# A change to a kernel

A Trainium2 kernel in raw Bass. Each change is traced through the code before it is run; then its result is given, and at the end why.

## The inputs

The reference program's inputs, by name, type and shape:

~~~text
L0_attn_x: float32 [4, 2048, 512]
L0_attn_ocr_context: float32 [4, 1024, 512]
L0_attn_Wq: float32 [512, 512]
L0_attn_bq: float32 [512]
L0_attn_Wk: float32 [512, 512]
L0_attn_bk: float32 [512]
L0_attn_Wv: float32 [512, 512]
L0_attn_bv: float32 [512]
L0_attn_Wo: float32 [512, 512]
L0_attn_bo: float32 [512]
L0_attn_ocr_bias: float32 [512]
L0_ffn_weight: float32 [512, 512]
L0_ffn_bias: float32 [512]
~~~

## The kernel

This version passes the check below. Parts that the changes do not touch are left out, as marked.

~~~python
import itertools
import math
from contextlib import ExitStack
import concourse.bass as bass
from concourse import mybir
F32 = mybir.dt.float32
F32R = mybir.dt.float32r
FP8 = mybir.dt.float8e4
ALU = mybir.AluOpType
ACT = mybir.ActivationFunctionType
AX = mybir.AxisListType
P = 128
D = 512
KB = D // P
B, S = 4, 2048
CH = 512
TT = CH // P
NCH = B * S // CH
QC = S // CH
HD = 32
HG = 4
NHG = D // (HG * HD)
NG = NHG * B
KT = S // P
SCALE = 1.0 / math.sqrt(HD)
BAND_R, BAND_V = 2, 0.1
EPS = 1e-5
FP6_MAX, QBLK, Q_EPS = 7.5, 32, 1e-30
NB = D // QBLK
GRID = 64.0
def at_least(eng, sem, value):
    if isinstance(value, int) and value <= 0:
        return
    eng.wait_ge(sem, value)
def f32(ap):
    return ap.bitcast(F32)
def build(nc, x, wq, wk, wv, wo, bq, bk, bv, bo, ocr_bias, ffn_w, ffn_b, out):
    x_ch = x.rearrange("(c t p) d -> c p t d", t=TT, p=P)
    out_ch = out.rearrange("(c t p) d -> c p t d", t=TT, p=P)
    def dram(name, shape):
        return nc.dram_tensor(name, shape, F32, kind="Internal").ap()
# ... lines 42 to 50 left out
    ctx = ExitStack()
    with ctx:
        def sem(name):
            return ctx.enter_context(nc.semaphore(name))
        ident = ctx.enter_context(nc.sbuf_tensor("ident", [P, P], F32))
        band_f = ctx.enter_context(nc.sbuf_tensor("band_f", [P, P + 2 * BAND_R], F32))
# ... lines 57 to 60 left out
def blocks(ap):
    return ap.rearrange("p t (b k) -> p t b k", k=QBLK)
# ... lines 63 to 73 left out
LN_STEPS = TT + 6
def project(nc, sem, ident, band_f, x_ch, wq, wk, wv, wo, bq, bk, bv, bo, ocr_bias, ffn_w,
# ... lines 76 to 88 left out
    NP = 3 * KB
    RING = 4
    ctx = ExitStack()
    with ctx:
        def sb(name, shape, dt=F32):
            return ctx.enter_context(nc.sbuf_tensor(name, shape, dt))
# ... lines 95 to 110 left out
        ps_t = ctx.enter_context(nc.psum_tensor("ps_t", [P, KB, CH], F32))
        ps_p = ctx.enter_context(nc.psum_tensor("ps_p", [P, RING, CH], F32))
        block = ctx.enter_context(nc.Block())
        @block.gpsimd
        def _(pool):
            nc.gpsimd.memset(ident[:], 0.0).then_inc(consts, 1)
            nc.gpsimd.memset(band_f[:], math.exp(BAND_V)).then_inc(consts, 1)
            nc.gpsimd.memset(eps[:], EPS).then_inc(consts, 1)
            pool.wait_ge(consts, 3)
            nc.gpsimd.affine_select(out=ident[:], in_=ident[:], compare_op=ALU.not_equal, fill=1.0, base=0,
                                    pattern=[[-1, P]], channel_multiplier=1).then_inc(consts, 1)
            nc.gpsimd.affine_select(out=band_f[:], in_=band_f[:], compare_op=ALU.is_ge, fill=1.0, base=0,
                                    pattern=[[1, P + 2 * BAND_R]], channel_multiplier=-1).then_inc(consts, 1)
            pool.wait_ge(consts, 5)
            nc.gpsimd.affine_select(out=band_f[:], in_=band_f[:], compare_op=ALU.is_ge, fill=1.0, base=2 * BAND_R,
                                    pattern=[[-1, P + 2 * BAND_R]], channel_multiplier=1).then_inc(consts, 1)
            def add_bias(c):
                pool.wait_ge(x_loaded, 16 * c + 16)
                at_least(pool, xb_out, 16 * c)
                nc.gpsimd.tensor_tensor(xb[:], xin[:], bo_row[:].unsqueeze(1).to_broadcast([P, TT, D]),
                                        ALU.add).then_inc(xb_ready, 1)
            pool.wait_ge(bo_loaded, 16)
            add_bias(0)
            add_bias(1)
            pool.wait_ge(wo_hi_done, 1)
            nc.gpsimd.tensor_tensor(wo_lo[:], wo_raw, f32(wo_hi[:]), ALU.subtract).then_inc(wo_split, 1)
            with pool.Fori(2, NCH) as c:
                add_bias(c)
        @block.sync
        def _(sp):
            sp.dma_start(xin[:], x_ch[0]).then_inc(x_loaded, 16)
            for n, w in enumerate((wq, wk, wv)):
                sp.dma_start(w_raw[:, n], w.rearrange("(k p) n -> p k n", p=P)).then_inc(w_loaded[n], 16)
                if n > 0:
                    continue
                for m, b in enumerate((bq, bk, ocr_bias)):
                    sp.dma_start(bias[:, m, :], b).then_inc(b_loaded, 16)
                sp.dma_start(bv_row[:], bv.partition_broadcast(P)).then_inc(b_loaded, 16)
                sp.dma_start(bo_row[:], bo.partition_broadcast(P)).then_inc(bo_loaded, 16)
            def store_xb(c):
                sp.wait_ge(xb_ready, c + 1)
                sp.dma_start(xb_d[c], xb[:]).then_inc(xb_out, 16)
            def load_x(c):
                store_xb(c - 1)
                sp.wait_ge(xhat_ready, TT * c)
                sp.dma_start(xin[:], x_ch[c]).then_inc(x_loaded, 16)
            def chunk(c, more, first=False):
                for n in range(2 * NHG):
                    if n == 0 and first:
                        sp.wait_ge(w_split, 1)
                        sp.dma_start(fw, ffn_w.rearrange("(t p) k -> p t k", p=P)).then_inc(fw_loaded, 16)
                    if n == 3 and first:
                        sp.wait_ge(w_split, 2)
                        sp.dma_start(wo_raw, wo.rearrange("(k p) n -> p k n", p=P)).then_inc(wo_loaded, 16)
                    if n == 2 * NHG - 2 and more:
                        load_x(c + 2)
                    hi_d, lo_d = (q_hi_d, q_lo_d) if n < NHG else (k_hi_d, k_lo_d)
                    sp.wait_ge(bank_free, RING + NP * c + n + 1)
                    sp.dma_start(hi_d[n % NHG * NCH + c], f32(s_hi[:, n % RING])).then_inc(part_out[n % RING], 16)
                    sp.dma_start(lo_d[n % NHG * NCH + c], f32(s_lo[:, n % RING])).then_inc(part_out[n % RING], 16)
                sp.wait_ge(bank_free, RING + NP * c + NP)
                for g in range(NHG):
                    sp.dma_start(v_d[g * NCH + c].rearrange("t p d -> p t d"),
                                 v_st[:, :, g * P:(g + 1) * P]).then_inc(v_out, 16)
                if first:
                    sp.wait_ge(wd_lo_done, KB)
                    sp.dma_start(wd_hi_d, f32(wd_hi[:])).then_inc(late_out, 16)
                    sp.dma_start(wd_lo_d, f32(wd_lo[:])).then_inc(late_out, 16)
                    sp.wait_ge(wo_split, 1)
                    sp.dma_start(wo_hi_d, f32(wo_hi[:])).then_inc(late_out, 16)
                    sp.dma_start(wo_lo_d, f32(wo_lo[:])).then_inc(late_out, 16)
            load_x(1)
            chunk(0, True, True)
            with sp.Fori(1, NCH - 2) as c:
                chunk(c, True)
            chunk(NCH - 2, False)
            store_xb(NCH - 1)
            chunk(NCH - 1, False)
            sp.wait_ge(late_out, 64)
            sp.wait_ge(xb_out, 16 * NCH)
            for s in part_out:
                sp.wait_ge(s, 64 * NCH)
            sp.wait_ge(v_out, 16 * NHG * NCH)
        @block.vector
        def _(v):
            v.sem_inc(bank_free, RING)
            def moments(c):
                v.wait_ge(x_loaded, 16 * c + 16)
                for t in range(TT):
                    nc.vector.bn_stats(stats[:, t, :], xin[:, t, :]).then_inc(ln_steps, 1)
                ln_variance(nc, v, ln_steps, LN_STEPS * c + TT, stats, mom)
# ... lines 202 to 209 left out
            def split_w(n):
                v.wait_ge(w_hi_done, n + 1)
                nc.vector.tensor_tensor(w_lo[:, n], w_raw[:, n], f32(w_hi[:, n]), ALU.subtract).then_inc(w_split, 1)
            def fw_scales():
                v.wait_ge(fw_loaded, 16)
                nc.vector.tensor_reduce(peak[:], blocks(fw), AX.X, ALU.max, apply_absolute_value=True).then_inc(fw_quant, 1)
                v.wait_ge(fw_quant, 1)
                nc.vector.tensor_scalar(qs[:], peak[:], GRID / FP6_MAX, GRID * Q_EPS, ALU.mult, ALU.max).then_inc(fw_quant, 1)
                v.wait_ge(fw_quant, 2)
                nc.vector.reciprocal(qr[:], qs[:]).then_inc(fw_quant, 1)
            def fw_round():
                v.wait_ge(fw_quant, 3)
                nc.vector.tensor_tensor(blocks(fw_q[:]), blocks(fw), qr[:].unsqueeze(3).to_broadcast([P, TT, NB, QBLK]),
                                        ALU.mult, saturate=False).then_inc(fw_quant, 1)
            def fw_scale_back():
                v.wait_ge(fw_quant, 4)
                nc.vector.tensor_tensor(blocks(fw_d[:]), blocks(fw_q[:]), qs[:].unsqueeze(3).to_broadcast([P, TT, NB, QBLK]),
                                        ALU.mult).then_inc(fw_quant, 1)
            def fw_parts():
                for k in range(KB):
                    v.wait_ge(wd_hi_done, k + 1)
                    nc.vector.tensor_tensor(wd_lo[:, k, :], ps_t[:, k, :], f32(wd_hi[:, k, :]),
                                            ALU.subtract).then_inc(wd_lo_done, 1)
            def chunk(c, more, split_w=lambda n: None, first=False):
# ... lines 234 to 238 left out
                for n in range(2 * NHG):
# ... lines 240 to 250 left out
                    nc.vector.scalar_tensor_tensor(
                        out=s_lo[:, n % RING], in0=ps_p[:, n % RING], scalar=bias[:, n // NHG, n % NHG:n % NHG + 1],
                        in1=f32(s_hi[:, n % RING]), op0=ALU.add, op1=ALU.subtract).then_inc(bank_free, 1)
                at_least(v, v_out, 16 * NHG * c)
                for t in range(TT):
                    if t == 0 and first:
# ... lines 257 to 269 left out
        @block.scalar
        def _(act):
            def std_of(c):
                act.wait_ge(ln_steps, LN_STEPS * c + LN_STEPS)
                nc.scalar.activation(std[:], mom[:, 3, :], ACT.Sqrt, bias=eps[:], scale=1.0 / D).then_inc(std_ready, 1)
            def split_w(n):
                act.wait_ge(w_loaded[n], 16)
                nc.scalar.activation(w_hi[:, n], w_raw[:, n], ACT.Copy).then_inc(w_hi_done, 1)
            def chunk(c, more, split_w=lambda n: None, first=False):
                split_w(0)
                for k in range(KB):
                    act.wait_ge(turned, KB * c + k + 1)
                    if k == 0:
                        at_least(act, proj_done, NP * c)
                    nc.scalar.activation(x_hi[:, k, :], ps_t[:, k, :], ACT.Copy).then_inc(xt_hi, 1)
                for n in range(2 * NHG):
                    if n in (1, 5):
                        split_w(n // 4 + 1)
                    if n == 3 and more:
                        std_of(c + 1)
                    act.wait_ge(proj_done, NP * c + n + 1)
                    at_least(act, part_out[n % RING], 64 * c + 32 * (n // RING))
                    nc.scalar.activation(s_hi[:, n % RING], ps_p[:, n % RING], ACT.Identity,
                                         bias=bias[:, n // NHG, n % NHG:n % NHG + 1]).then_inc(part_hi, 1)
                if first:
                    act.wait_ge(wo_loaded, 16)
                    nc.scalar.activation(wo_hi[:], wo_raw, ACT.Copy).then_inc(wo_hi_done, 1)
                    for k in range(KB):
                        act.wait_ge(wd_turned, k + 1)
                        nc.scalar.activation(wd_hi[:, k, :], ps_t[:, k, :], ACT.Copy).then_inc(wd_hi_done, 1)
            act.wait_ge(consts, 6)
            std_of(0)
            act.wait_ge(bias_ready, 1)
            chunk(0, True, split_w, True)
            with act.Fori(1, NCH - 1) as c:
                chunk(c, True)
            chunk(NCH - 1, False)
        @block.tensor
        def _(pe):
            def turn(c):
                pe.wait_ge(xhat_ready, TT * c + TT)
                if not isinstance(c, int):
                    pe.wait_ge(wd_lo_done, KB)
                for k in range(KB):
                    for t in range(TT):
                        last = nc.tensor.transpose(ps_t[:, k, t * P:(t + 1) * P], xhat[:, t, k * P:(k + 1) * P], ident[:])
                    last.then_inc(turned, 1)
            def turn_weights():
                pe.wait_ge(fw_quant, 5)
                for k in range(KB):
                    for t in range(TT):
                        last = nc.tensor.transpose(ps_t[:, k, t * P:(t + 1) * P], fw_d[:, t, k * P:(k + 1) * P], ident[:])
                    last.then_inc(wd_turned, 1)
            def products(c, n):
                if n % 4 == 0:
                    pe.wait_ge(w_split, n // 4 + 1)
                pe.wait_ge(bank_free, NP * c + n + 1)
                for k in range(KB):
                    if n == 0:
                        pe.wait_ge(xt_lo, KB * c + k + 1)
                    if n < 2 * NHG:
                        w, cols = n // NHG, slice(n % NHG * P, n % NHG * P + P)
                        terms = ((w_hi[:, w, k, cols], x_hi[:, k, :]), (w_hi[:, w, k, cols], x_lo[:, k, :]),
                                 (w_lo[:, w, k, cols], x_hi[:, k, :]))
                    else:
                        toks = slice(n % TT * P, n % TT * P + P)
                        terms = ((x_hi[:, k, toks], w_hi[:, 2, k, :]), (x_hi[:, k, toks], w_lo[:, 2, k, :]),
                                 (x_lo[:, k, toks], w_hi[:, 2, k, :]))
                    for j, (lhs, rhs) in enumerate(terms):
                        last = nc.tensor.matmul(ps_p[:, n % RING], lhs, rhs, start=(k == 0 and j == 0),
                                                stop=(k == KB - 1 and j == 2))
                last.then_inc(proj_done, 1)
            pe.wait_ge(consts, 6)
            turn(0)
            for n in range(NP):
                if n == 10:
                    turn_weights()
                products(0, n)
            with pe.Fori(1, NCH) as c:
                turn(c)
                for n in range(NP):
                    products(c, n)
def attend(nc, sem, ident, band_f, q_hi_d, q_lo_d, k_hi_d, k_lo_d, v_d, o_hi_d, o_lo_d, sum_d, rec_d):
    NU = NG * QC
    ST = NU * KT
    NM = ST // 2
    LEAD = 4
    ROWS = 3 * HD
    RING_S, RING_M = 3, 3
    MAXES = HG * TT * QC
    TURN_AFTER = 8
    SLOTS = 8
    PAIRS = KT // 2
    MERGES = PAIRS // 2 - 1
    SUM_AT = (4, 6)
    NDEN = HG * CH // P
    q_loaded = [sem(f"q_loaded{i}") for i in range(QC)]
    k_loaded = [sem(f"k_loaded{i}") for i in range(QC)]
    v_loaded = [sem(f"v_loaded{i}") for i in range(QC)]
    ones_set, max_scored, max_taken, max_row, shift_loaded = (
        sem("ones_set"), sem("max_scored"), sem("max_taken"), sem("max_row"), sem("shift_loaded"))
    scored, p_ready, banded, paired = sem("scored"), sem("p_ready"), sem("banded"), sem("paired")
    merged = [sem(f"merged{i}") for i in range(2)]
    pv_done, sum_done, o_copied, sum_copied, o_out, sum_out = (
        sem("pv_done"), sem("sum_done"), sem("o_copied"), sem("sum_copied"), sem("o_out"), sem("sum_out"))
    den_loaded, den_inverted, rec_out, rec_loaded = (
        sem("den_loaded"), sem("den_inverted"), sem("rec_out"), sem("rec_loaded"))
    o_scaled, o_hi_done, o_split = sem("o_scaled"), sem("o_hi_done"), sem("o_split")
    def near(s):
        u, kt = s // KT % QC, s % KT
        first, last = kt * P - BAND_R - u * CH, kt * P + P + BAND_R - u * CH
        a, b = max(first, 0), min(last, CH)
        return (a, b, a - first) if a < b else None
    bands_to = list(itertools.accumulate(int(near(s) is not None) for s in range(ST)))
    def max_seq(unit, j):
        return MAXES * unit + j + (unit - 1 + (j >= TURN_AFTER) if unit else 0)
    def turn_seq(unit):
        return MAXES * (unit + 1) + unit + (TURN_AFTER if unit < NU - 1 else 0)
    def max_at(s, m):
        at = HG * (s + KT + LEAD) + m
        return at // MAXES, at % MAXES
    def merges_to(m):
        return MERGES * (m // PAIRS) + m % PAIRS // 2
    ctx = ExitStack()
    with ctx:
        def sb(name, shape, dt=F32):
            return ctx.enter_context(nc.sbuf_tensor(name, shape, dt))
        q_st = sb("q_st", [P, QC, HG, CH], F32R)
        k_st = sb("k_st", [P, 2, QC, HG, CH], F32R)
        v_sb = sb("v_sb", [P, KT, P])
        p_sb = sb("p_sb", [P, SLOTS, HG, CH])
        acc = sb("acc", [P, 2, 2, HG, CH])
        ones = sb("ones", [P, HD])
        o_lo, o_hi = sb("o_lo", [P, CH], F32R), sb("o_hi", [P, CH], F32R)
        o_st, sum_st, rec_b = f32(o_lo[:]), f32(o_hi[:]), f32(o_hi[:])
        den, rec = sb("den", [P, NDEN]), sb("rec", [P, NDEN])
        part_max = sb("part_max", [P, 2, HG * TT, QC])
        neg_max = sb("neg_max", [P, HG * TT])
        shift = sb("shift", [HG * TT, P], F32R)
        ps_s = ctx.enter_context(nc.psum_tensor("ps_s", [P, RING_S, CH], F32))
        ps_m = ctx.enter_context(nc.psum_tensor("ps_m", [P, RING_M, CH], F32))
        ps_o = ctx.enter_context(nc.psum_tensor("ps_o", [P, CH], F32))
        ps_d = ctx.enter_context(nc.psum_tensor("ps_d", [P, CH], F32))
        block = ctx.enter_context(nc.Block())
        @block.sync
        def _(sp):
            def load_q(g, u):
                for r, part in enumerate((q_hi_d, q_hi_d, q_lo_d)):
                    sp.dma_start(f32(q_st[r * HD:(r + 1) * HD, u]),
                                 part[QC * g + u].rearrange("(h d) t -> d h t", d=HD)).then_inc(q_loaded[u], 16)
            def load_k(g, u):
                for r, part in enumerate((k_hi_d, k_lo_d, k_hi_d)):
                    sp.dma_start(f32(k_st[r * HD:(r + 1) * HD, g % 2, u]),
                                 part[QC * g + u].rearrange("(h d) t -> d h t", d=HD)).then_inc(k_loaded[u], 16)
            def load_v(g, u):
                sp.dma_start(v_sb[:, u * TT:(u + 1) * TT, :],
                             v_d[QC * g + u].rearrange("t p d -> p t d")).then_inc(v_loaded[u], 16)
            def put_shift(unit):
                sp.wait_ge(max_taken, turn_seq(unit) + 1)
                sp.dma_start(f32(q_st[ROWS:ROWS + 1, unit % QC]).rearrange("o h (t q) -> o (h t) q", q=P),
                             f32(shift[:])).then_inc(shift_loaded, 16)
            def spread(unit_d):
                return unit_d.rearrange("h t -> (h t)").rearrange("(p n) -> p n", n=NDEN)
            def store_o(unit):
                sp.wait_ge(o_split, unit + 1)
                sp.dma_start(o_hi_d[unit], f32(o_hi[:])).then_inc(o_out, 16)
                sp.dma_start(o_lo_d[unit], f32(o_lo[:])).then_inc(o_out, 16)
            def store_sum(unit):
                sp.wait_ge(sum_copied, unit + 1)
                sp.dma_start(sum_d[unit], sum_st[::HD, :]).then_inc(sum_out, 16)
            def load_den(unit):
                sp.wait_ge(sum_out, 16 * (unit + 1))
                sp.dma_start(den[:], spread(sum_d[unit])).then_inc(den_loaded, 16)
            def store_rec(unit):
                sp.wait_ge(den_inverted, unit + 1)
                sp.dma_start(spread(rec_d[unit]), rec[:]).then_inc(rec_out, 16)
            def load_rec(unit):
                sp.wait_ge(rec_out, 16 * (unit + 1))
                sp.dma_start(rec_b, rec_d[unit].unsqueeze(1).to_broadcast([HG, HD, CH])).then_inc(rec_loaded, 16)
            for u in range(QC):
                load_q(0, u)
                load_k(0, u)
            for u in range(QC):
                load_v(0, u)
            put_shift(0)
            for unit in range(NU + 1):
                g, u = unit // QC, unit % QC
                for kt in range(KT):
                    s = KT * unit + kt
                    if unit > 0:
                        if kt == 7:
                            store_sum(unit - 1)
                        if kt == 8:
                            load_den(unit - 1)
                        if kt == 10:
                            store_rec(unit - 1)
                        if kt == 11:
                            load_rec(unit - 1)
                    if unit == NU:
                        continue
                    if 0 < g and u == 0 and kt == 3:
                        sp.wait_ge(pv_done, KT * unit)
                        load_v(g, QC - 1)
                    if g + 1 < NG:
                        if kt == 1 and u > 0:
                            sp.wait_ge(scored, HG * (s - 1))
                            load_q(g + 1, u - 1)
                        if kt in (5, 8) and u < 2:
                            sp.wait_ge(scored, HG * KT * QC * g)
                            load_k(g + 1, 2 * u + (kt == 8))
                        if u == QC - 1 and kt in (7, 11, 15):
                            n = (kt - 7) // 4
                            sp.wait_ge(pv_done, KT * unit + TT * (n + 1))
                            load_v(g + 1, n)
                    if 0 < g and u == 0 and kt == 1:
                        sp.wait_ge(scored, HG * (s - 1))
                        load_q(g, QC - 1)
                    if kt == KT - 2 and unit + 1 < NU:
                        put_shift(unit + 1)
                    if kt == KT - 1 and unit > 0:
                        store_o(unit - 1)
            store_o(NU - 1)
            sp.wait_ge(o_out, 32 * NU)
            sp.wait_ge(sum_out, 16 * NU)
            sp.wait_ge(rec_out, 16 * NU)
        @block.tensor
        def _(pe):
            def maximum(unit, j):
                g, u = unit // QC, unit % QC
                n, h, t = j // (HG * TT), j // TT % HG, j % TT
                if j == 0:
                    pe.wait_ge(q_loaded[u], 48 * (g + 1))
                if u == 0 and j % (HG * TT) == 0:
                    pe.wait_ge(k_loaded[n], 48 * (g + 1))
                seq = max_seq(unit, j)
                at_least(pe, max_taken, seq - RING_M + 1)
                nc.tensor.matmul(ps_m[:, seq % RING_M, :], q_st[0:ROWS, u, h, t * P:(t + 1) * P],
                                 k_st[0:ROWS, g % 2, n, h, :], start=True, stop=True).then_inc(max_scored, 1)
            def turn(unit):
                seq = turn_seq(unit)
                pe.wait_ge(max_taken, seq - RING_M + 1)
                pe.wait_ge(max_row, unit + 1)
                nc.tensor.transpose(ps_m[0:HG * TT, seq % RING_M, 0:P], neg_max[:], ident[:]).then_inc(max_scored, 1)
            def ahead(unit, j):
                if unit < NU:
                    maximum(unit, j)
                if j == TURN_AFTER - 1 and unit <= NU:
                    turn(unit - 1)
            def score(s, h):
                unit, kt = s // KT, s % KT
                if h == 0 and kt == 0:
                    pe.wait_ge(shift_loaded, 16 * (unit + 1))
                at_least(pe, p_ready, HG * s + h - RING_S + 1)
                nc.tensor.matmul(ps_s[:, (HG * s + h) % RING_S, :],
                                 k_st[0:ROWS + 1, unit // QC % 2, kt // TT, h, kt % TT * P:(kt % TT + 1) * P],
                                 q_st[0:ROWS + 1, unit % QC, h, :], start=True, stop=True).then_inc(scored, 1)
            def weigh(s):
                unit, kt = s // KT, s % KT
                if kt == 0:
                    at_least(pe, o_copied, unit)
                if unit % QC == 0 and kt % TT == 0:
                    pe.wait_ge(v_loaded[kt // TT], 16 * (unit // QC + 1))
                pe.wait_ge(p_ready, HG * (s + 1))
                if near(s):
                    pe.wait_ge(banded, bands_to[s])
                for h in range(HG):
                    last = nc.tensor.matmul(ps_o[h * HD:(h + 1) * HD, :], v_sb[:, kt, h * HD:(h + 1) * HD],
                                            p_sb[:, s % SLOTS, h, :], start=(kt == 0), stop=(kt == KT - 1))
                last.then_inc(pv_done, 1)
            def add_keys(unit, n):
                if n == 0:
                    at_least(pe, sum_copied, unit)
                pe.wait_ge(merged[n], 16 * MERGES * (unit + 1))
                for h in range(HG):
                    last = nc.tensor.matmul(ps_d[h * HD:(h + 1) * HD, :], ones[:], acc[:, unit % 2, n, h, :],
                                            start=(n == 0), stop=(n == 1))
                last.then_inc(sum_done, 1)
            pe.wait_ge(ones_set, 3)
            for j in range(MAXES):
                maximum(0, j)
            for j in range(HG * LEAD):
                ahead(1, j)
            for s in range(ST + SUM_AT[1] + 1):
                if s < ST:
                    for h in range(HG):
                        score(s, h)
                        ahead(*max_at(s, h))
                if 2 <= s < ST + 2:
                    weigh(s - 2)
                if s >= KT and s % KT in SUM_AT:
                    add_keys(s // KT - 1, SUM_AT.index(s % KT))
        @block.scalar
        def _(act):
            def copy_o(unit):
                act.wait_ge(pv_done, KT * (unit + 1))
                at_least(act, o_out, 32 * unit)
                nc.scalar.activation(o_st, ps_o[:], ACT.Copy).then_inc(o_copied, 1)
            def copy_sum(unit):
                act.wait_ge(sum_done, 2 * (unit + 1))
                at_least(act, o_out, 32 * unit)
                nc.scalar.activation(sum_st, ps_d[:], ACT.Copy).then_inc(sum_copied, 1)
            def o_high(unit):
                act.wait_ge(o_scaled, unit + 1)
                nc.scalar.activation(o_hi[:], o_st, ACT.Copy).then_inc(o_hi_done, 1)
            for s in range(ST):
                unit, kt = s // KT, s % KT
                if kt == 2 and unit > 0:
                    copy_o(unit - 1)
                if kt == 7 and unit > 0:
                    copy_sum(unit - 1)
                if kt == 13 and unit > 0:
                    o_high(unit - 1)
                if s >= SLOTS:
                    old = (s - SLOTS) // 2
                    act.wait_ge(pv_done, s - SLOTS + 1)
                    act.wait_ge(paired, old + 1)
                    if s % 2 == 0 and old % PAIRS > 1:
                        act.wait_ge(merged[old % 2], 16 * merges_to(old))
                for h in range(HG):
                    act.wait_ge(scored, HG * s + h + 1)
                    nc.scalar.activation(p_sb[:, s % SLOTS, h, :], ps_s[:, (HG * s + h) % RING_S, :], ACT.Exp,
                                         scale=SCALE).then_inc(p_ready, 1)
            copy_o(NU - 1)
            copy_sum(NU - 1)
            o_high(NU - 1)
        @block.vector
        def _(v):
            def take(unit, j):
                seq = max_seq(unit, j)
                n, col = j // (HG * TT), j % (HG * TT)
                v.wait_ge(max_scored, seq + 1)
                nc.vector.tensor_reduce(part_max[:, unit % 2, col, n:n + 1], ps_m[:, seq % RING_M, :], AX.X,
                                        ALU.max).then_inc(max_taken, 1)
            def rows(unit):
                v.wait_ge(max_taken, max_seq(unit, MAXES - 1) + 1)
                nc.vector.tensor_reduce(neg_max[:], part_max[:, unit % 2], AX.X, ALU.max, negate=True).then_inc(max_row, 1)
            def turn(unit):
                v.wait_ge(max_scored, turn_seq(unit) + 1)
                at_least(v, shift_loaded, 16 * unit)
                nc.vector.tensor_copy(shift[:], ps_m[0:HG * TT, turn_seq(unit) % RING_M, 0:P]).then_inc(max_taken, 1)
            def ahead(unit, j):
                if unit < NU:
                    take(unit, j)
                if j == 0 and unit <= NU:
                    rows(unit - 1)
                if j == TURN_AFTER - 1 and unit <= NU:
                    turn(unit - 1)
            def spread_band(s):
                if not near(s):
                    return
                q0, q1, f0 = near(s)
                v.wait_ge(p_ready, HG * (s + 1))
                view = p_sb[:, s % SLOTS, :, q0:q1]
                factor = band_f[:, f0:f0 + q1 - q0].unsqueeze(1).to_broadcast([P, HG, q1 - q0])
                nc.vector.tensor_tensor(view, view, factor, ALU.mult).then_inc(banded, 1)
            def invert(unit):
                v.wait_ge(den_loaded, 16 * (unit + 1))
                at_least(v, rec_out, 16 * unit)
                nc.vector.reciprocal(rec[:], den[:]).then_inc(den_inverted, 1)
            nc.vector.memset(ones[:], 1.0).then_inc(ones_set, 1)
            for j in range(MAXES):
                take(0, j)
            for j in range(HG * LEAD):
                ahead(1, j)
            for m in range(NM):
                if m > 0:
                    spread_band(2 * m - 1)
                for s in (2 * m, 2 * m + 1):
                    for h in range(HG):
                        ahead(*max_at(s, h))
                spread_band(2 * m)
                if m % PAIRS == 4 and m > PAIRS:
                    invert(m // PAIRS - 1)
            spread_band(2 * NM - 1)
            invert(NU - 1)
        @block.gpsimd
        def _(pool):
            def scale_o(unit):
                pool.wait_ge(o_copied, unit + 1)
                pool.wait_ge(rec_loaded, 16 * (unit + 1))
                nc.gpsimd.tensor_tensor(o_st, o_st, rec_b, ALU.mult).then_inc(o_scaled, 1)
            def o_low(unit):
                pool.wait_ge(o_hi_done, unit + 1)
                nc.gpsimd.tensor_tensor(o_lo[:], o_st, f32(o_hi[:]), ALU.subtract).then_inc(o_split, 1)
            for i in range(2):
                nc.gpsimd.memset(f32(k_st[ROWS:ROWS + 1, i]), 1.0).then_inc(ones_set, 1)
            for m in range(NM):
                s = 2 * m
                pool.wait_ge(p_ready, HG * (s + 2))
                if near(s) or near(s + 1):
                    pool.wait_ge(banded, bands_to[s + 1])
                unit, n = m // PAIRS, m % PAIRS
                p_even, p_odd, total = p_sb[:, s % SLOTS], p_sb[:, (s + 1) % SLOTS], acc[:, unit % 2, n % 2]
                if n < 2:
                    at_least(pool, sum_done, 2 * (unit - 2) + n + 1)
                    nc.gpsimd.tensor_tensor(total, p_even, p_odd, ALU.add).then_inc(paired, 1)
                else:
                    pool.wait_ge(pv_done, s + 1)
                    nc.gpsimd.tensor_tensor(p_even, p_even, p_odd, ALU.add).then_inc(paired, 1)
                    at_least(pool, merged[n % 2], 16 * (merges_to(m) - 1))
                    pool.wait_ge(paired, m + 1)
                    pool.dma_start(total, p_even, accum_op=ALU.add).then_inc(merged[n % 2], 16)
                if n == 4 and unit > 0:
                    scale_o(unit - 1)
                if n == 5 and unit > 0:
                    o_low(unit - 1)
            scale_o(NU - 1)
            o_low(NU - 1)
def finish(nc, sem, ident, ffn_b, xb_d, wo_hi_d, wo_lo_d, wd_hi_d, wd_lo_d, o_hi_d, o_lo_d, out_ch):
    wo_in, wd_in, o_in, xb_in, fb_in = (
        [sem(f"wo_in{i}") for i in range(2)], sem("wd_in"), [sem(f"o_in{i}") for i in range(2)],
        [sem(f"xb_in{i}") for i in range(2)], sem("fb_in"))
    fb_split, fb_ready, consts2 = sem("fb_split"), sem("fb_ready"), sem("consts2")
    out_projected, x1_ready, ln2_steps, std2_ready, rstd2_ready = (
# ... lines 684 to 688 left out
    QS = TT + 3
    ctx = ExitStack()
    with ctx:
        def sb(name, shape, dt=F32):
            return ctx.enter_context(nc.sbuf_tensor(name, shape, dt))
        wo_hi, wo_lo = sb("wo_hi2", [P, KB, D], F32R), sb("wo_lo2", [P, KB, D], F32R)
        wd_hi, wd_lo = sb("wd_hi2", [P, KB, D], F32R), sb("wd_lo2", [P, KB, D], F32R)
        o_hi, o_lo = sb("o_hi2", [P, 2, NHG, CH], F32R), sb("o_lo2", [P, 2, NHG, CH], F32R)
        xb, x1 = sb("xb2", [P, 2, TT, D]), sb("x1", [P, 2, TT, D])
        y, y_q, xd = sb("y", [P, TT, D]), sb("y_q", [P, TT, D], FP8), sb("xd", [P, TT, D])
        t_hi, t_lo = sb("t_hi", [P, KB, CH], F32R), sb("t_lo", [P, KB, CH], F32R)
        res = sb("res", [P, 2, TT, D])
        fb_raw, fb_low = sb("fb_raw", [1, D]), sb("fb_low", [1, D], F32R)
# ... lines 702 to 706 left out
        ps_t = ctx.enter_context(nc.psum_tensor("ps_t2", [P, KB, CH], F32))
        ps_r = ctx.enter_context(nc.psum_tensor("ps_r", [P, TT, CH], F32))
        block = ctx.enter_context(nc.Block())
        @block.sync
        def _(sp):
            def o_by_chunk(part_d, c):
                return part_d.rearrange("(g c) p t -> c p g t", g=NHG)[c]
            def load_o(c):
                at_least(sp, out_projected, TT * (c - 1))
                sp.dma_start(f32(o_hi[:, c % 2]), o_by_chunk(o_hi_d, c)).then_inc(o_in[c % 2], 16)
                sp.dma_start(f32(o_lo[:, c % 2]), o_by_chunk(o_lo_d, c)).then_inc(o_in[c % 2], 16)
            def load_xb(c):
                at_least(sp, x1_ready, TT * (c - 1))
                sp.dma_start(xb[:, c % 2], xb_d[c]).then_inc(xb_in[c % 2], 16)
            def store(c):
                sp.wait_ge(res_ready, TT * c + TT)
                sp.dma_start(out_ch[c], res[:, c % 2]).then_inc(out_done[c % 2], 16)
            sp.dma_start(f32(wo_hi[:]), wo_hi_d).then_inc(wo_in[0], 16)
            load_o(0)
            sp.dma_start(f32(wo_lo[:]), wo_lo_d).then_inc(wo_in[1], 16)
            load_xb(0)
            sp.dma_start(fb_raw[:], ffn_b.unsqueeze(0)).then_inc(fb_in, 16)
            load_o(1)
            sp.dma_start(f32(wd_hi[:]), wd_hi_d).then_inc(wd_in, 16)
            sp.dma_start(f32(wd_lo[:]), wd_lo_d).then_inc(wd_in, 16)
            load_xb(1)
            sp.wait_ge(fb_split, 2)
            sp.dma_start(f32(fb[1:2, :]), f32(fb_low[:])).then_inc(fb_ready, 16)
            for c in range(2, NCH + 2):
                if c < NCH:
                    load_o(c)
                    load_xb(c)
                store(c - 2)
            for i in range(2):
                sp.wait_ge(out_done[i], 16 * (NCH // 2))
        @block.gpsimd
        def _(pool):
            nc.gpsimd.memset(eps2[:], EPS).then_inc(consts2, 1)
            nc.gpsimd.memset(f32(ones2[:]), 1.0).then_inc(consts2, 1)
        @block.scalar
        def _(act):
            def high(c):
                for k in range(KB):
                    act.wait_ge(turned2, KB * c + k + 1)
                    if k == 0:
                        at_least(act, ffn_done, TT * c)
                    nc.scalar.activation(t_hi[:, k, :], ps_t[:, k, :], ACT.Copy).then_inc(t_hi_done, 1)
            def normalise(c):
                act.wait_ge(ln2_steps, LN_STEPS * c + LN_STEPS)
                nc.scalar.activation(std[:], mom[:, 3, :], ACT.Sqrt, bias=eps2[:], scale=1.0 / D).then_inc(std2_ready, 1)
                act.wait_ge(rstd2_ready, 2 * c + 2)
                at_least(act, quant, QS * c)
                for t in range(TT):
                    nc.scalar.activation(y[:, t, :], x1[:, c % 2, t, :], ACT.Identity, bias=nmr[:, t:t + 1],
                                         scale=rstd[:, t:t + 1]).then_inc(y_ready, 1)
            act.wait_ge(consts2, 2)
            act.wait_ge(fb_in, 16)
            nc.scalar.activation(fb[0:1, :], fb_raw[:], ACT.Copy).then_inc(fb_split, 1)
            normalise(0)
            for c in range(NCH):
                high(c)
                if c + 1 < NCH:
                    normalise(c + 1)
        @block.vector
        def _(v):
            def quantise(c, between):
                b3 = [P, TT, NB, QBLK]
                for t in range(TT):
                    v.wait_ge(y_ready, TT * c + t + 1)
                    nc.vector.tensor_reduce(peak[:, t, :], y[:, t, :].rearrange("p (b k) -> p b k", k=QBLK), AX.X,
                                            ALU.max, apply_absolute_value=True).then_inc(quant, 1)
                between(0)
                v.wait_ge(quant, QS * c + TT)
                nc.vector.tensor_scalar(qs[:], peak[:], GRID / FP6_MAX, GRID * Q_EPS, ALU.mult, ALU.max).then_inc(quant, 1)
                v.wait_ge(quant, QS * c + TT + 1)
                nc.vector.reciprocal(qr[:], qs[:]).then_inc(quant, 1)
# ... lines 783 to 786 left out
                v.wait_ge(quant, QS * c + TT + 3)
                at_least(v, turned2, KB * c)
                nc.vector.tensor_tensor(blocks(xd[:]), blocks(y_q[:]), qs[:].unsqueeze(3).to_broadcast(b3),
                                        ALU.mult).then_inc(xd_ready, 1)
                between(2)
            def low(c):
                for k in range(KB):
                    v.wait_ge(t_hi_done, KB * c + k + 1)
                    nc.vector.tensor_tensor(t_lo[:, k, :], ps_t[:, k, :], f32(t_hi[:, k, :]),
                                            ALU.subtract).then_inc(t_lo_done, 1)
# ... lines 797 to 804 left out
            def norm_factors(c):
                ln_variance(nc, v, ln2_steps, LN_STEPS * c + TT, stats, mom)
                v.wait_ge(std2_ready, c + 1)
                nc.vector.reciprocal(rstd[:], std[:]).then_inc(rstd2_ready, 1)
                v.wait_ge(rstd2_ready, 2 * c + 1)
                nc.vector.scalar_tensor_tensor(out=nmr[:], in0=mom[:, 0, :], scalar=-1.0, in1=rstd[:],
                                               op0=ALU.mult, op1=ALU.mult).then_inc(rstd2_ready, 1)
            def last_sum(c, t):
                if t == 0:
                    at_least(v, out_done[c % 2], 16 * (c // 2))
                v.wait_ge(ffn_done, TT * c + t + 1)
                nc.vector.tensor_tensor(res[:, c % 2, t, :], ps_r[:, t, :], x1[:, c % 2, t, :], ALU.add).then_inc(res_ready, 1)
# ... lines 817 to 833 left out
        def _(pe):
            def out_project(c, tiles):
                for t in tiles:
                    if t == 0:
                        pe.wait_ge(o_in[c % 2], 32 * (c // 2 + 1))
                    if c == 1:
                        pe.wait_ge(x1_ready, t + 1)
                    if c > 1:
                        pe.wait_ge(res_ready, TT * (c - 2) + t + 1)
                    for k in range(NHG):
                        toks = slice(t * P, (t + 1) * P)
                        terms = ((o_hi[:, c % 2, k, toks], wo_hi[:, k, :]), (o_lo[:, c % 2, k, toks], wo_hi[:, k, :]),
                                 (o_hi[:, c % 2, k, toks], wo_lo[:, k, :]))
                        for j, (lhs, rhs) in enumerate(terms):
                            if c == 0 and t == 0 and k == 0 and j != 1:
                                pe.wait_ge(wo_in[j // 2], 16)
                            last = nc.tensor.matmul(ps_r[:, t, :], lhs, rhs, start=(k == 0 and j == 0),
                                                    stop=(k == NHG - 1 and j == 2))
                    last.then_inc(out_projected, 1)
            def turn(c):
                pe.wait_ge(xd_ready, c + 1)
                at_least(pe, t_lo_done, KB * c)
                for k in range(KB):
                    for t in range(TT):
                        last = nc.tensor.transpose(ps_t[:, k, t * P:(t + 1) * P], xd[:, t, k * P:(k + 1) * P], ident[:])
                    last.then_inc(turned2, 1)
            def linear(c):
                for t in range(TT):
                    if c + 1 < NCH:
                        pe.wait_ge(x1_ready, TT * (c + 1) + t + 1)
                    else:
                        pe.wait_ge(x1_ready, TT * c + t + 1)
                        pe.wait_ge(res_ready, TT * (c - 1) + t + 1)
                    nc.tensor.matmul(ps_r[:, t, :], ones2[:], fb[:], start=True, stop=False)
                    for k in range(KB):
                        if t == 0:
                            pe.wait_ge(t_lo_done, KB * c + k + 1)
                        toks = slice(t * P, (t + 1) * P)
                        terms = ((t_hi[:, k, toks], wd_hi[:, k, :]), (t_hi[:, k, toks], wd_lo[:, k, :]),
                                 (t_lo[:, k, toks], wd_hi[:, k, :]))
                        for j, (lhs, rhs) in enumerate(terms):
                            last = nc.tensor.matmul(ps_r[:, t, :], lhs, rhs, start=False,
                                                    stop=(k == KB - 1 and j == 2))
                    last.then_inc(ffn_done, 1)
            out_project(0, range(TT))
            for c in range(NCH):
                if c + 1 < NCH:
                    out_project(c + 1, (0, 1))
                turn(c)
                if c + 1 < NCH:
                    out_project(c + 1, (2, 3))
                if c == 0:
                    pe.wait_ge(consts2, 2)
                    pe.wait_ge(fb_ready, 16)
                    pe.wait_ge(wd_in, 32)
                linear(c)
def kernel(L0_attn_x, L0_attn_ocr_context, L0_attn_Wq, L0_attn_bq, L0_attn_Wk, L0_attn_bk, L0_attn_Wv,
# ... lines 891 to 905 left out
    aps = {n: nc.dram_tensor(f"in_{n}", a.shape, mybir.dt.from_np(a.dtype), kind="ExternalInput").ap()
           for n, a in layout.items()}
    out = nc.dram_tensor("out_y", (B * S, D), F32, kind="ExternalOutput").ap()
# ... lines 909 to 912 left out
~~~

## The check

Each version is built for the chip and then run in the instruction-level simulator with its race detector on. The run must end, and the outputs must be finite and agree with the reference within bounds. A version can fail by a data race, a semaphore race, a deadlock, NaN or inf, wrong values, a read of memory that it has not written, or a refusal by the build. The simulator fills memory that was never written with NaN and refuses most reads of bytes that still belong to an earlier tile. The race detector takes semaphore waits and drains, with what follows from them, as order. Queue order serves between TensorE's matmuls and transposes, except in the row-tile case below; on another engine it does not order a compute instruction's write after an earlier compute instruction's read, whatever the distance. It also counts as data races, when nothing orders them, two engines on one PSUM bank and 32-partition quadrant, reads included; two matmuls from different row tiles of one tiling mode into one bank and quadrant; and two Pool instructions in which different Q7 cores both read or both write the same 16 partitions, the cores being counted from each operand's start partition. A wait on an engine's compute instruction covers its earlier compute instructions. Most reads of SBUF or PSUM bytes last written under another tensor's name are refused, padding included.

## Change 1, to the kernel above

~~~diff
--- before.py
+++ after.py
@@ -355,13 +355,14 @@
     NM = ST // 2
     LEAD = 4
     ROWS = 3 * HD
-    RING_S, RING_M = 3, 3
+    RING_S, RING_M = 3, 4
     MAXES = HG * TT * QC
     TURN_AFTER = 8
     SLOTS = 8
     PAIRS = KT // 2
     MERGES = PAIRS // 2 - 1
-    SUM_AT = (4, 6)
+    SUM_AT = 7
+    SUM_AFTER = HG * (SUM_AT + LEAD + 1)
     NDEN = HG * CH // P
     q_loaded = [sem(f"q_loaded{i}") for i in range(QC)]
     k_loaded = [sem(f"k_loaded{i}") for i in range(QC)]
@@ -381,10 +382,20 @@
         a, b = max(first, 0), min(last, CH)
         return (a, b, a - first) if a < b else None
     bands_to = list(itertools.accumulate(int(near(s) is not None) for s in range(ST)))
-    def max_seq(unit, j):
+    def max_no(unit, j):
         return MAXES * unit + j + (unit - 1 + (j >= TURN_AFTER) if unit else 0)
-    def turn_seq(unit):
+    def turn_no(unit):
         return MAXES * (unit + 1) + unit + (TURN_AFTER if unit < NU - 1 else 0)
+    def sums_before(unit, j):
+        return max(unit - 2 + (j >= SUM_AFTER), 0)
+    def max_place(unit, j):
+        return max_no(unit, j) + sums_before(unit, j)
+    def turn_place(unit):
+        return turn_no(unit) + (sums_before(unit + 1, TURN_AFTER) if unit < NU - 1 else NU - 2)
+    def sum_place(unit):
+        return max_place(unit + 2, SUM_AFTER) - 1 if unit < NU - 2 else MAXES * NU + NU + unit
+    sum_places = {sum_place(unit): unit for unit in range(NU)}
+    sums_to = list(itertools.accumulate(int(place in sum_places) for place in range(sum_place(NU - 1) + 1)))
     def max_at(s, m):
         at = HG * (s + KT + LEAD) + m
         return at // MAXES, at % MAXES
@@ -409,7 +420,6 @@
         ps_s = ctx.enter_context(nc.psum_tensor("ps_s", [P, RING_S, CH], F32))
         ps_m = ctx.enter_context(nc.psum_tensor("ps_m", [P, RING_M, CH], F32))
         ps_o = ctx.enter_context(nc.psum_tensor("ps_o", [P, CH], F32))
-        ps_d = ctx.enter_context(nc.psum_tensor("ps_d", [P, CH], F32))
         block = ctx.enter_context(nc.Block())
         @block.sync
         def _(sp):
@@ -425,7 +435,7 @@
                 sp.dma_start(v_sb[:, u * TT:(u + 1) * TT, :],
                              v_d[QC * g + u].rearrange("t p d -> p t d")).then_inc(v_loaded[u], 16)
             def put_shift(unit):
-                sp.wait_ge(max_taken, turn_seq(unit) + 1)
+                sp.wait_ge(max_taken, turn_no(unit) + 1)
                 sp.dma_start(f32(q_st[ROWS:ROWS + 1, unit % QC]).rearrange("o h (t q) -> o (h t) q", q=P),
                              f32(shift[:])).then_inc(shift_loaded, 16)
             def spread(unit_d):
@@ -457,13 +467,13 @@
                 for kt in range(KT):
                     s = KT * unit + kt
                     if unit > 0:
-                        if kt == 7:
+                        if kt == 8:
                             store_sum(unit - 1)
-                        if kt == 8:
+                        if kt == 9:
                             load_den(unit - 1)
-                        if kt == 10:
+                        if kt == 11:
                             store_rec(unit - 1)
-                        if kt == 11:
+                        if kt == 12:
                             load_rec(unit - 1)
                     if unit == NU:
                         continue
@@ -494,6 +504,13 @@
             sp.wait_ge(rec_out, 16 * NU)
         @block.tensor
         def _(pe):
+            def free_bank(place):
+                old = place - RING_M
+                if old in sum_places:
+                    pe.wait_ge(sum_copied, sum_places[old] + 1)
+                else:
+                    at_least(pe, max_taken, old + 1 - sums_to[max(old, 0)])
+                return place % RING_M
             def maximum(unit, j):
                 g, u = unit // QC, unit % QC
                 n, h, t = j // (HG * TT), j // TT % HG, j % TT
@@ -501,15 +518,13 @@
                     pe.wait_ge(q_loaded[u], 48 * (g + 1))
                 if u == 0 and j % (HG * TT) == 0:
                     pe.wait_ge(k_loaded[n], 48 * (g + 1))
-                seq = max_seq(unit, j)
-                at_least(pe, max_taken, seq - RING_M + 1)
-                nc.tensor.matmul(ps_m[:, seq % RING_M, :], q_st[0:ROWS, u, h, t * P:(t + 1) * P],
+                bank = free_bank(max_place(unit, j))
+                nc.tensor.matmul(ps_m[:, bank, :], q_st[0:ROWS, u, h, t * P:(t + 1) * P],
                                  k_st[0:ROWS, g % 2, n, h, :], start=True, stop=True).then_inc(max_scored, 1)
             def turn(unit):
-                seq = turn_seq(unit)
-                pe.wait_ge(max_taken, seq - RING_M + 1)
+                bank = free_bank(turn_place(unit))
                 pe.wait_ge(max_row, unit + 1)
-                nc.tensor.transpose(ps_m[0:HG * TT, seq % RING_M, 0:P], neg_max[:], ident[:]).then_inc(max_scored, 1)
+                nc.tensor.transpose(ps_m[0:HG * TT, bank, 0:P], neg_max[:], ident[:]).then_inc(max_scored, 1)
             def ahead(unit, j):
                 if unit < NU:
                     maximum(unit, j)
@@ -536,28 +551,31 @@
                     last = nc.tensor.matmul(ps_o[h * HD:(h + 1) * HD, :], v_sb[:, kt, h * HD:(h + 1) * HD],
                                             p_sb[:, s % SLOTS, h, :], start=(kt == 0), stop=(kt == KT - 1))
                 last.then_inc(pv_done, 1)
-            def add_keys(unit, n):
-                if n == 0:
-                    at_least(pe, sum_copied, unit)
-                pe.wait_ge(merged[n], 16 * MERGES * (unit + 1))
-                for h in range(HG):
-                    last = nc.tensor.matmul(ps_d[h * HD:(h + 1) * HD, :], ones[:], acc[:, unit % 2, n, h, :],
-                                            start=(n == 0), stop=(n == 1))
+            def add_keys(unit):
+                bank = free_bank(sum_place(unit))
+                for n in range(2):
+                    pe.wait_ge(merged[n], 16 * MERGES * (unit + 1))
+                    for h in range(HG):
+                        last = nc.tensor.matmul(ps_m[h * HD:(h + 1) * HD, bank, :], ones[:], acc[:, unit % 2, n, h, :],
+                                                start=(n == 0), stop=(n == 1))
                 last.then_inc(sum_done, 1)
             pe.wait_ge(ones_set, 3)
             for j in range(MAXES):
                 maximum(0, j)
             for j in range(HG * LEAD):
                 ahead(1, j)
-            for s in range(ST + SUM_AT[1] + 1):
+            for s in range(ST + SUM_AT + 1):
                 if s < ST:
                     for h in range(HG):
                         score(s, h)
                         ahead(*max_at(s, h))
-                if 2 <= s < ST + 2:
-                    weigh(s - 2)
-                if s >= KT and s % KT in SUM_AT:
-                    add_keys(s // KT - 1, SUM_AT.index(s % KT))
+                if s % 2 == 1 and s < ST + 2:
+                    if s > 2:
+                        weigh(s - 2)
+                    if s < ST:
+                        weigh(s - 1)
+                if s >= KT and s % KT == SUM_AT:
+                    add_keys(s // KT - 1)
         @block.scalar
         def _(act):
             def copy_o(unit):
@@ -565,9 +583,9 @@
                 at_least(act, o_out, 32 * unit)
                 nc.scalar.activation(o_st, ps_o[:], ACT.Copy).then_inc(o_copied, 1)
             def copy_sum(unit):
-                act.wait_ge(sum_done, 2 * (unit + 1))
+                act.wait_ge(sum_done, unit + 1)
                 at_least(act, o_out, 32 * unit)
-                nc.scalar.activation(sum_st, ps_d[:], ACT.Copy).then_inc(sum_copied, 1)
+                nc.scalar.activation(sum_st, ps_m[:, sum_place(unit) % RING_M, :], ACT.Copy).then_inc(sum_copied, 1)
             def o_high(unit):
                 act.wait_ge(o_scaled, unit + 1)
                 nc.scalar.activation(o_hi[:], o_st, ACT.Copy).then_inc(o_hi_done, 1)
@@ -575,9 +593,9 @@
                 unit, kt = s // KT, s % KT
                 if kt == 2 and unit > 0:
                     copy_o(unit - 1)
-                if kt == 7 and unit > 0:
+                if kt == 8 and unit > 0:
                     copy_sum(unit - 1)
-                if kt == 13 and unit > 0:
+                if kt == 14 and unit > 0:
                     o_high(unit - 1)
                 if s >= SLOTS:
                     old = (s - SLOTS) // 2
@@ -595,18 +613,17 @@
         @block.vector
         def _(v):
             def take(unit, j):
-                seq = max_seq(unit, j)
                 n, col = j // (HG * TT), j % (HG * TT)
-                v.wait_ge(max_scored, seq + 1)
-                nc.vector.tensor_reduce(part_max[:, unit % 2, col, n:n + 1], ps_m[:, seq % RING_M, :], AX.X,
+                v.wait_ge(max_scored, max_no(unit, j) + 1)
+                nc.vector.tensor_reduce(part_max[:, unit % 2, col, n:n + 1], ps_m[:, max_place(unit, j) % RING_M, :], AX.X,
                                         ALU.max).then_inc(max_taken, 1)
             def rows(unit):
-                v.wait_ge(max_taken, max_seq(unit, MAXES - 1) + 1)
+                v.wait_ge(max_taken, max_no(unit, MAXES - 1) + 1)
                 nc.vector.tensor_reduce(neg_max[:], part_max[:, unit % 2], AX.X, ALU.max, negate=True).then_inc(max_row, 1)
             def turn(unit):
-                v.wait_ge(max_scored, turn_seq(unit) + 1)
+                v.wait_ge(max_scored, turn_no(unit) + 1)
                 at_least(v, shift_loaded, 16 * unit)
-                nc.vector.tensor_copy(shift[:], ps_m[0:HG * TT, turn_seq(unit) % RING_M, 0:P]).then_inc(max_taken, 1)
+                nc.vector.tensor_copy(shift[:], ps_m[0:HG * TT, turn_place(unit) % RING_M, 0:P]).then_inc(max_taken, 1)
             def ahead(unit, j):
                 if unit < NU:
                     take(unit, j)
@@ -632,13 +649,12 @@
             for j in range(HG * LEAD):
                 ahead(1, j)
             for m in range(NM):
-                if m > 0:
-                    spread_band(2 * m - 1)
                 for s in (2 * m, 2 * m + 1):
                     for h in range(HG):
                         ahead(*max_at(s, h))
-                spread_band(2 * m)
-                if m % PAIRS == 4 and m > PAIRS:
+                        if h == 1 and s > 0:
+                            spread_band(s - 1)
+                if m % PAIRS == 5 and m > PAIRS:
                     invert(m // PAIRS - 1)
             spread_band(2 * NM - 1)
             invert(NU - 1)
@@ -661,7 +677,7 @@
                 unit, n = m // PAIRS, m % PAIRS
                 p_even, p_odd, total = p_sb[:, s % SLOTS], p_sb[:, (s + 1) % SLOTS], acc[:, unit % 2, n % 2]
                 if n < 2:
-                    at_least(pool, sum_done, 2 * (unit - 2) + n + 1)
+                    at_least(pool, sum_done, unit - 1)
                     nc.gpsimd.tensor_tensor(total, p_even, p_odd, ALU.add).then_inc(paired, 1)
                 else:
                     pool.wait_ge(pv_done, s + 1)
@@ -669,9 +685,9 @@
                     at_least(pool, merged[n % 2], 16 * (merges_to(m) - 1))
                     pool.wait_ge(paired, m + 1)
                     pool.dma_start(total, p_even, accum_op=ALU.add).then_inc(merged[n % 2], 16)
-                if n == 4 and unit > 0:
+                if n == 5 and unit > 0:
                     scale_o(unit - 1)
-                if n == 5 and unit > 0:
+                if n == 6 and unit > 0:
                     o_low(unit - 1)
             scale_o(NU - 1)
             o_low(NU - 1)
~~~

### Trace

1. Hunks in order, all inside `attend`.
- Constants: `RING_M` 3 to 4, `SUM_AT` becomes 7, and `SUM_AFTER` = 4*(7+4+1) = 48.
- Numbering: `max_no`/`turn_no` keep the old formulas. `max_place`, `turn_place`, `sum_place`, `sum_places` and `sums_to` are added.
- PSUM: `ps_d` is removed.
- SP: `put_shift` uses `turn_no`. The sum, den and rec transfers move to kt 8, 9, 11, 12.
- PE: `free_bank` is new. `maximum`, `turn` and `add_keys` take banks of `ps_m`. `sum_done` rises once per unit, and `weigh` runs in pairs on odd s.
- ACT: `copy_sum` reads `ps_m` at kt 8; `o_high` moves to kt 14.
- DVE: `take`, `rows` and `turn` are renumbered. `spread_band(s-1)` runs after h 1 of s; `invert` is at m%8 = 5.
- Pool: the `sum_done` threshold is `unit - 1`; `scale_o` is at n 5, `o_low` at n 6.

2. Space and names. PSUM is 3 + 4 + 1 = 8 banks, exactly the eight. `max_seq`, `turn_seq`, `ps_d` and `SUM_AT.index` have no remaining use; `attend` is printed whole. SBUF does not change.

3. Numbers: NU = 64, KT = 16, ST = 1024, MAXES = 64. `max_no(1,7)` = 71, `turn_no(0)` = 72, `max_no(1,8)` = 73. `max_no(2,7)` = 136, `turn_no(1)` = 137. At the end `max_no(63,63)` = 4032+63+62+1 = 4158 and `turn_no(63)` = 4159, so there are 4160 maxima and turns without gaps. `max_scored` and `max_taken` count only these, since `add_keys` raises only `sum_done`. The thresholds in `take`, `rows`, `turn` and `put_shift` are therefore right.

4. Do the places match PE issue order? For s = 16U+kt, `max_at` gives unit U+1, j = 4kt+16+m while kt < 12. At kt 7 the last j is 47, then `add_keys(U-1)` issues, then j 48 at kt 8. With w = U-1, `sum_place(w)` = `max_place(w+2,48) - 1` = `max_no(w+2,48)` + w, and j 47 has place `max_no(w+2,48)` - 1 + w, one below. Unit 2: j 47 is number 177, place 177; sum 0 is 178; j 48 is number 178 plus one sum = 179. No gap.

5. Turns: `turn(unit)` follows j 7 of unit+1, when sums 0..unit-2 are issued, that is unit-1 sums; `sums_before(unit+1, 8)` gives max(unit-1, 0). Last: `turn(63)` issues at s = 62*16+13, after `add_keys(61)` at kt 7, hence 62 sums and place 4159+62 = 4221; `NU - 2` = 62 agrees. Sums 62 and 63 get 4096+64+62 = 4222 and 4223, banks 2 and 3, in sequence.

6. Is any bank overwritten too soon? `free_bank` looks at place-4. For an ordinary old place it waits `max_taken` at `old + 1 - sums_to[old]`, the number of takes up to old inclusive. Sum 0 at 178: old 174, `sums_to` 0, threshold 175. Place 182 has old 178, so it waits `sum_copied` 1. Place 183: old 179, `sums_to` 1, threshold 179, which is number 178 taken. Place 0: old -4, threshold negative, skipped. Sum 63: old 4219, threshold 4220-62 = 4158, below the 4160 total. DVE's next read of a sum's bank comes through `max_scored` after that `sum_copied` wait, so ACT and DVE reads of the bank are ordered too.

7. Does the sum accumulate correctly? The Trainium skill's PSUM page says `first_mm` clears bits by bank and written quadrant. Four `start=True` matmuls go to four separate quadrants, then four without start add. Nothing else enters the bank between, and `copy_sum` reads 128 written partitions. The operands remain float32 `ones` and `acc`.

8. Could the new bank wait close a cycle? After `add_keys` at kt 7, kt 8 issues j 48, 49, 50 and then `score(s,3)` before j 51, the sum's place+4. That score waits `p_ready` 4s+1, the first exp of kt 8, which ACT issues after `copy_sum`. `copy_sum` waits `sum_done`, already issued, and `o_out` 32w, from `store_o(w-1)` at SP kt 15 of unit w. All lie earlier. `add_keys(w)` needs `merged` for the three merges of each half; the last is Pool m = 8w+7, needing `weigh(16w+14)` at PE s = 16w+15 and bands through 16w+15 at DVE s = 16w+16. Also earlier.

9. Pairing. s=1 gives `weigh(0)`, s=3 gives 1 and 2, s=1023 gives 1021 and 1022, s=1025 gives 1023: each once, in order. `weigh(s-1)` needs `banded` for s-1; DVE does it after take (s,1), whose matmul PE issued before the weigh. `p_ready` 4s comes from the scores of s-1. That does not block.

10. Unit start: at s = 16U+1 PE runs `weigh(16U-1)`, then `weigh(16U)` waiting `o_copied` U. ACT's `copy_o(U-1)` at kt 2 follows the exps of kt 0 and 1, all of whose scores are issued, and waits `pv_done` 16U, given by the weigh just before. Its `o_out` comes from SP unit U-1. This tightest point closes.

11. Bands: `spread_band` runs 0..1022 in the loop and 1023 after it, so `bands_to` still matches. Pool at m waits band 2m+1, done at DVE s = 2m+2, h 1; PE reaches that with `p_ready` 4s-1 and no weigh of 2m+1. Slot reuse keeps its `pv_done`, `paired` and `merged` waits, and the Pool write to `p_even` waits `pv_done` s+1.

12. Delayed chain: `copy_sum` kt 8, `store_sum`, `load_den` waiting `sum_out`, `invert` after the takes of kt 11, `store_rec`, `load_rec`, `scale_o` at n 5, `o_high` kt 14, `o_low` n 6, `store_o` kt 15. Does `invert` need Pool n 5? ACT through kt 11 needs only `paired` for n 1, so no. Does Pool n 6 need exps blocked behind `o_high`? It needs `p_ready` through kt 13, and the band for kt 13 needs scores (14,0) and (14,1), thresholds 4s-2 and 4s-1, both met. Overwriting `o_hi` by `load_rec` follows `sum_out`; the next `copy_sum` waits `o_out`.

13. SP order: at kt 11 `store_rec` precedes `load_v`, which waits `pv_done` of kt 7. `put_shift(unit+1)` at kt 14 needs the turn issued at kt 13. Unit 64 still reaches kt 8, 9, 11, 12 before its `continue`, serving unit 63.

14. `acc` reuse: Pool waits `sum_done` at `unit - 1`, meaning `add_keys(unit-2)` is complete, which is the last reader of `acc[:, unit % 2]`. Both halves are read before that single increment. The threshold is 0 or below for units 0 and 1.

15. Final units: ACT's closing `copy_sum(63)` waits `sum_done` 64, given at s = 1031, the last trip of `range(1032)`. `invert(62)` runs at m = 509, `invert(63)` after the loop.

16. Weighing: no fault found. The riskiest new access is the sum sharing the `ps_m` ring, read by ACT while PE and DVE use the neighbouring banks; `pe.wait_ge(sum_copied, sum_places[old] + 1)` closes it, and the place count agrees with issue order at start, middle and end. The forecast is a pass; what risk remains lies in a missed wait cycle.

Verdict before the run: it passes the check (chance of passing: 90 in 100).

### Result

The version passed the check.

## Why change 1 passed

A near version deadlocked:

~~~text
DeadlockException: Deadlock detected!
simulate(): machine quiescent with 46 timeline(s) still parked — deadlock:
  core 0 I-1267: parked on SemWait { wait: SyncWait { sync_type: semaphore, id: 166, ant_name: Some("den_inverted"), wait_mode: sem_ge_imm, wait_value: Some(3), wait_reg: None }, receive_overhead_ns: 0 }
  core 0 I-26310: parked on SemWait { wait: SyncWait { sync_type: semaphore, id: 156, ant_name: Some("paired"), wait_mode: sem_ge_imm, wait_value: Some(26), wait_reg: None }, receive_overhead_ns: 4 }
[cut]
~~~

From that version to this one:

~~~diff
--- before.py
+++ after.py
@@ -678,5 +678,5 @@
                 p_even, p_odd, total = p_sb[:, s % SLOTS], p_sb[:, (s + 1) % SLOTS], acc[:, unit % 2, n % 2]
                 if n < 2:
-                    at_least(pool, sum_done, 2 * (unit - 2) + n + 1)
+                    at_least(pool, sum_done, unit - 1)
                     nc.gpsimd.tensor_tensor(total, p_even, p_odd, ALU.add).then_inc(paired, 1)
                 else:
~~~

The place most easily broken is the reuse of `acc[:, unit % 2, n % 2]`. `add_keys` now sums both halves and raises `sum_done` once per unit, so the line that keeps it right is `at_least(pool, sum_done, unit - 1)`. It asks for `add_keys(unit - 2)`, the last reader of those bytes.

The near version kept `2 * (unit - 2) + n + 1`, made for two increments per unit. Units 0 to 2 still get through: at unit 2 the thresholds are 1 and 2, and `add_keys(1)` issues at s = 39, before ACT needs those pairs. At unit 3, n = 0 asks for 3, given at s = 55. With n = 1, m = 25, it asks for 4, which only `add_keys(3)` gives, at s = 71.

ACT at s = 58 has `old` = 25 and waits `paired` 26, the value in the message; that parked instruction is likely this one. Without those exponentials PE never reaches s = 71. `store_rec(2)` then waits `den_inverted` 3, the other printed wait, since `invert(2)` comes at m = 29, behind maxima that the stalled PE does not issue. The rule is counting in the code: a wait must match its semaphore's increments.

On a chip. No chip run of this version is shown, and a pass in the simulator leaves that open.

The trace in hindsight. Step 14 decided it: `sum_done` at `unit - 1` means "`add_keys(unit-2)` is complete", one increment covers both halves, and the threshold is 0 or below for units 0 and 1. That is the line in which the near version differs. Recounted: unit 3 waits for 2, given by `add_keys(1)` at s = 39, well before ACT's wait at s = 58. The place numbers recount (177, 178, 179; 4221, 4222, 4223), as do the totals of 4160 and the last trip s = 1031. The pass settles, for the simulator, the doubt left in step 16 about a missed wait cycle. No step rested on left-out lines.

To carry over. When a change merges several increments of a semaphore into one, recompute every threshold on it in all engines, and run the old formula for several units, since here it first blocked only at the fourth.
